# Hand-synchronised DLRM tower kernel: embedding gather, three CIN layers with split-precision matmuls, and the top MLP

A Trainium2 kernel in raw Bass, reviewed for correctness before it was run.

## The reference

~~~python
import numpy as np
import jax
import jax.numpy as jnp
def _softmax(x, axis=-1):
    return jax.nn.softmax(x, axis=axis)
def _gelu(x):
    return jax.nn.gelu(x, approximate=True)
def _silu(x):
    return jax.nn.silu(x)
def _sigmoid(x):
    return jax.nn.sigmoid(x)
def _layernorm(x, axis=-1, eps=1e-05):
    m = jnp.mean(x, axis=axis, keepdims=True)
    v = jnp.var(x, axis=axis, keepdims=True)
    return (x - m) / jnp.sqrt(v + eps)
def _scatter_add(tgt, idx, src, axis=0):
    return tgt.at[idx].add(src)
def _segment_sum(src, seg, n):
    return jax.ops.segment_sum(src, seg, n)
kernel_name = 'mk_dlrm_tower_d1_rec_r8_261d0f'
def setup_inputs(seed: int=0):
    np.random.seed(seed)
    _w = jnp.asarray
    def _rec_inputs():
        import jax
        import jax.numpy as jnp
        _tk = jax.random.key(seed)
        dense_ctx = jax.random.normal(jax.random.fold_in(_tk, 190), (512, 16), jnp.float32)
        ids = jnp.stack([jax.random.randint(jax.random.fold_in(_tk, 200 + f), (512,), 0, v, jnp.int32) for f, v in enumerate([125000, 1250, 125000, 1250, 125000, 1250, 1000, 125000, 1250, 1000, 1000, 1000, 12500, 1250, 1000, 1000, 1250, 1000, 125000, 1250, 1250, 125000, 125000, 125000, 1000, 1250, 12500, 125000, 1250, 1250, 12500, 125000, 1000, 1250, 1000, 1000, 125000, 125000, 1250, 125000])], axis=1)
        tbl_0 = 0.05 * jax.random.normal(jax.random.fold_in(_tk, 500 + 0), (125000, 16), jnp.float32)
        tbl_1 = 0.05 * jax.random.normal(jax.random.fold_in(_tk, 500 + 1), (1250, 16), jnp.float32)
        tbl_2 = 0.05 * jax.random.normal(jax.random.fold_in(_tk, 500 + 2), (125000, 16), jnp.float32)
        tbl_3 = 0.05 * jax.random.normal(jax.random.fold_in(_tk, 500 + 3), (1250, 16), jnp.float32)
        tbl_4 = 0.05 * jax.random.normal(jax.random.fold_in(_tk, 500 + 4), (125000, 16), jnp.float32)
        tbl_5 = 0.05 * jax.random.normal(jax.random.fold_in(_tk, 500 + 5), (1250, 16), jnp.float32)
        tbl_6 = 0.05 * jax.random.normal(jax.random.fold_in(_tk, 500 + 6), (1000, 16), jnp.float32)
        tbl_7 = 0.05 * jax.random.normal(jax.random.fold_in(_tk, 500 + 7), (125000, 16), jnp.float32)
        tbl_8 = 0.05 * jax.random.normal(jax.random.fold_in(_tk, 500 + 8), (1250, 16), jnp.float32)
        tbl_9 = 0.05 * jax.random.normal(jax.random.fold_in(_tk, 500 + 9), (1000, 16), jnp.float32)
        tbl_10 = 0.05 * jax.random.normal(jax.random.fold_in(_tk, 500 + 10), (1000, 16), jnp.float32)
        tbl_11 = 0.05 * jax.random.normal(jax.random.fold_in(_tk, 500 + 11), (1000, 16), jnp.float32)
        tbl_12 = 0.05 * jax.random.normal(jax.random.fold_in(_tk, 500 + 12), (12500, 16), jnp.float32)
        tbl_13 = 0.05 * jax.random.normal(jax.random.fold_in(_tk, 500 + 13), (1250, 16), jnp.float32)
        tbl_14 = 0.05 * jax.random.normal(jax.random.fold_in(_tk, 500 + 14), (1000, 16), jnp.float32)
        tbl_15 = 0.05 * jax.random.normal(jax.random.fold_in(_tk, 500 + 15), (1000, 16), jnp.float32)
        tbl_16 = 0.05 * jax.random.normal(jax.random.fold_in(_tk, 500 + 16), (1250, 16), jnp.float32)
        tbl_17 = 0.05 * jax.random.normal(jax.random.fold_in(_tk, 500 + 17), (1000, 16), jnp.float32)
        tbl_18 = 0.05 * jax.random.normal(jax.random.fold_in(_tk, 500 + 18), (125000, 16), jnp.float32)
        tbl_19 = 0.05 * jax.random.normal(jax.random.fold_in(_tk, 500 + 19), (1250, 16), jnp.float32)
        tbl_20 = 0.05 * jax.random.normal(jax.random.fold_in(_tk, 500 + 20), (1250, 16), jnp.float32)
        tbl_21 = 0.05 * jax.random.normal(jax.random.fold_in(_tk, 500 + 21), (125000, 16), jnp.float32)
        tbl_22 = 0.05 * jax.random.normal(jax.random.fold_in(_tk, 500 + 22), (125000, 16), jnp.float32)
        tbl_23 = 0.05 * jax.random.normal(jax.random.fold_in(_tk, 500 + 23), (125000, 16), jnp.float32)
        tbl_24 = 0.05 * jax.random.normal(jax.random.fold_in(_tk, 500 + 24), (1000, 16), jnp.float32)
        tbl_25 = 0.05 * jax.random.normal(jax.random.fold_in(_tk, 500 + 25), (1250, 16), jnp.float32)
        tbl_26 = 0.05 * jax.random.normal(jax.random.fold_in(_tk, 500 + 26), (12500, 16), jnp.float32)
        tbl_27 = 0.05 * jax.random.normal(jax.random.fold_in(_tk, 500 + 27), (125000, 16), jnp.float32)
        tbl_28 = 0.05 * jax.random.normal(jax.random.fold_in(_tk, 500 + 28), (1250, 16), jnp.float32)
        tbl_29 = 0.05 * jax.random.normal(jax.random.fold_in(_tk, 500 + 29), (1250, 16), jnp.float32)
        tbl_30 = 0.05 * jax.random.normal(jax.random.fold_in(_tk, 500 + 30), (12500, 16), jnp.float32)
        tbl_31 = 0.05 * jax.random.normal(jax.random.fold_in(_tk, 500 + 31), (125000, 16), jnp.float32)
        tbl_32 = 0.05 * jax.random.normal(jax.random.fold_in(_tk, 500 + 32), (1000, 16), jnp.float32)
        tbl_33 = 0.05 * jax.random.normal(jax.random.fold_in(_tk, 500 + 33), (1250, 16), jnp.float32)
        tbl_34 = 0.05 * jax.random.normal(jax.random.fold_in(_tk, 500 + 34), (1000, 16), jnp.float32)
        tbl_35 = 0.05 * jax.random.normal(jax.random.fold_in(_tk, 500 + 35), (1000, 16), jnp.float32)
        tbl_36 = 0.05 * jax.random.normal(jax.random.fold_in(_tk, 500 + 36), (125000, 16), jnp.float32)
        tbl_37 = 0.05 * jax.random.normal(jax.random.fold_in(_tk, 500 + 37), (125000, 16), jnp.float32)
        tbl_38 = 0.05 * jax.random.normal(jax.random.fold_in(_tk, 500 + 38), (1250, 16), jnp.float32)
        tbl_39 = 0.05 * jax.random.normal(jax.random.fold_in(_tk, 500 + 39), (125000, 16), jnp.float32)
        _rk = jax.random.fold_in(_tk, 7)
        W_top1 = 0.05 * jax.random.normal(jax.random.fold_in(_tk, 801), (400, 512), jnp.float32)
        W_top2 = 0.0441942 * jax.random.normal(jax.random.fold_in(_tk, 802), (512, 256), jnp.float32)
        W_top3 = 0.0625 * jax.random.normal(jax.random.fold_in(_tk, 803), (256, 1), jnp.float32)
        b_top1 = jnp.zeros((512,), jnp.float32)
        b_top2 = jnp.zeros((256,), jnp.float32)
        return (dense_ctx, ids, tbl_0, tbl_1, tbl_2, tbl_3, tbl_4, tbl_5, tbl_6, tbl_7, tbl_8, tbl_9, tbl_10, tbl_11, tbl_12, tbl_13, tbl_14, tbl_15, tbl_16, tbl_17, tbl_18, tbl_19, tbl_20, tbl_21, tbl_22, tbl_23, tbl_24, tbl_25, tbl_26, tbl_27, tbl_28, tbl_29, tbl_30, tbl_31, tbl_32, tbl_33, tbl_34, tbl_35, tbl_36, tbl_37, tbl_38, tbl_39, W_top1, b_top1, W_top2, b_top2, W_top3)
    dense_ctx, ids, tbl_0, tbl_1, tbl_2, tbl_3, tbl_4, tbl_5, tbl_6, tbl_7, tbl_8, tbl_9, tbl_10, tbl_11, tbl_12, tbl_13, tbl_14, tbl_15, tbl_16, tbl_17, tbl_18, tbl_19, tbl_20, tbl_21, tbl_22, tbl_23, tbl_24, tbl_25, tbl_26, tbl_27, tbl_28, tbl_29, tbl_30, tbl_31, tbl_32, tbl_33, tbl_34, tbl_35, tbl_36, tbl_37, tbl_38, tbl_39, W_top1, b_top1, W_top2, b_top2, W_top3 = _rec_inputs()
    def _L0_rec_setup():
        import jax, jax.numpy as jnp
        import numpy as np
        B, M, D = (512, 40, 16)
        DIMS = [128, 128, 128]
        key = jax.random.key(seed)
        k_x, k0, k1, k2 = jax.random.split(key, 4)
        scale = lambda fan_in: (2.0 / fan_in) ** 0.5
        x0 = jax.random.normal(k_x, (B, M, D), dtype=jnp.float32)
        kern0 = jax.random.normal(k0, (DIMS[0], M, M), dtype=jnp.float32) * scale(M * M)
        kern1 = jax.random.normal(k1, (DIMS[1], DIMS[0], M), dtype=jnp.float32) * scale(DIMS[0] * M)
        kern2 = jax.random.normal(k2, (DIMS[2], DIMS[1], M), dtype=jnp.float32) * scale(DIMS[1] * M)
        return {'x0': x0, 'k0': kern0, 'k1': kern1, 'k2': kern2}
    _L0_rec_all = _L0_rec_setup()
    _L0_rec_in = {k: v for k, v in _L0_rec_all.items() if k in ('k0', 'k1', 'k2')}
    del _L0_rec_all
    return {'dense_ctx': dense_ctx, 'ids': ids, 'tbl_0': tbl_0, 'tbl_1': tbl_1, 'tbl_2': tbl_2, 'tbl_3': tbl_3, 'tbl_4': tbl_4, 'tbl_5': tbl_5, 'tbl_6': tbl_6, 'tbl_7': tbl_7, 'tbl_8': tbl_8, 'tbl_9': tbl_9, 'tbl_10': tbl_10, 'tbl_11': tbl_11, 'tbl_12': tbl_12, 'tbl_13': tbl_13, 'tbl_14': tbl_14, 'tbl_15': tbl_15, 'tbl_16': tbl_16, 'tbl_17': tbl_17, 'tbl_18': tbl_18, 'tbl_19': tbl_19, 'tbl_20': tbl_20, 'tbl_21': tbl_21, 'tbl_22': tbl_22, 'tbl_23': tbl_23, 'tbl_24': tbl_24, 'tbl_25': tbl_25, 'tbl_26': tbl_26, 'tbl_27': tbl_27, 'tbl_28': tbl_28, 'tbl_29': tbl_29, 'tbl_30': tbl_30, 'tbl_31': tbl_31, 'tbl_32': tbl_32, 'tbl_33': tbl_33, 'tbl_34': tbl_34, 'tbl_35': tbl_35, 'tbl_36': tbl_36, 'tbl_37': tbl_37, 'tbl_38': tbl_38, 'tbl_39': tbl_39, 'W_top1': W_top1, 'b_top1': b_top1, 'W_top2': W_top2, 'b_top2': b_top2, 'W_top3': W_top3, 'L0_rec_k0': _L0_rec_in['k0'], 'L0_rec_k1': _L0_rec_in['k1'], 'L0_rec_k2': _L0_rec_in['k2']}
def reference(dense_ctx, ids, tbl_0, tbl_1, tbl_2, tbl_3, tbl_4, tbl_5, tbl_6, tbl_7, tbl_8, tbl_9, tbl_10, tbl_11, tbl_12, tbl_13, tbl_14, tbl_15, tbl_16, tbl_17, tbl_18, tbl_19, tbl_20, tbl_21, tbl_22, tbl_23, tbl_24, tbl_25, tbl_26, tbl_27, tbl_28, tbl_29, tbl_30, tbl_31, tbl_32, tbl_33, tbl_34, tbl_35, tbl_36, tbl_37, tbl_38, tbl_39, W_top1, b_top1, W_top2, b_top2, W_top3, L0_rec_k0, L0_rec_k1, L0_rec_k2):
    import jax
    import jax.numpy as jnp
    def _L0_rec_ref(x0, k0, k1, k2):
        import jax, jax.numpy as jnp
        import numpy as np
        B, M, D = (512, 40, 16)
        DIMS = [128, 128, 128]
        x = x0
        outputs = []
        for k in (k0, k1, k2):
            x = jnp.einsum('bhd,bmd,ohm->bod', x, x0, k)
            outputs.append(jnp.sum(x, axis=-1))
        return jnp.concatenate(outputs, axis=1)
    e = jnp.stack([tbl_0[ids[:, 0]], tbl_1[ids[:, 1]], tbl_2[ids[:, 2]], tbl_3[ids[:, 3]], tbl_4[ids[:, 4]], tbl_5[ids[:, 5]], tbl_6[ids[:, 6]], tbl_7[ids[:, 7]], tbl_8[ids[:, 8]], tbl_9[ids[:, 9]], tbl_10[ids[:, 10]], tbl_11[ids[:, 11]], tbl_12[ids[:, 12]], tbl_13[ids[:, 13]], tbl_14[ids[:, 14]], tbl_15[ids[:, 15]], tbl_16[ids[:, 16]], tbl_17[ids[:, 17]], tbl_18[ids[:, 18]], tbl_19[ids[:, 19]], tbl_20[ids[:, 20]], tbl_21[ids[:, 21]], tbl_22[ids[:, 22]], tbl_23[ids[:, 23]], tbl_24[ids[:, 24]], tbl_25[ids[:, 25]], tbl_26[ids[:, 26]], tbl_27[ids[:, 27]], tbl_28[ids[:, 28]], tbl_29[ids[:, 29]], tbl_30[ids[:, 30]], tbl_31[ids[:, 31]], tbl_32[ids[:, 32]], tbl_33[ids[:, 33]], tbl_34[ids[:, 34]], tbl_35[ids[:, 35]], tbl_36[ids[:, 36]], tbl_37[ids[:, 37]], tbl_38[ids[:, 38]], tbl_39[ids[:, 39]]], axis=1)
    z = _L0_rec_ref(e, L0_rec_k0, L0_rec_k1, L0_rec_k2)
    z = z.reshape(z.shape[0], -1)
    h = jnp.concatenate([z, dense_ctx], axis=1)
    h = jnp.maximum(h @ W_top1 + b_top1, 0.0)
    h = jnp.maximum(h @ W_top2 + b_top2, 0.0)
    y = h @ W_top3
    return y
_drawn_inputs = setup_inputs
def setup_inputs(seed=0):
    import zlib
    import numpy as np
    out = dict(_drawn_inputs(seed))
    spreads = {'b_top1': (0.0, 0.528), 'b_top2': (0.0, 0.1)}
    factors = {'tbl_0': 7.591,
     'tbl_1': 6.686,
     'tbl_2': 6.364,
     'tbl_3': 6.631,
     'tbl_4': 6.862,
     'tbl_5': 7.075,
     'tbl_6': 7.29,
     'tbl_7': 7.436,
     'tbl_8': 6.744,
     'tbl_9': 7.481,
     'tbl_10': 7.136,
     'tbl_11': 6.693,
     'tbl_12': 6.404,
     'tbl_13': 6.931,
     'tbl_14': 6.94,
     'tbl_15': 7.043,
     'tbl_16': 6.983,
     'tbl_17': 6.378,
     'tbl_18': 7.213,
     'tbl_19': 6.766,
     'tbl_20': 7.567,
     'tbl_21': 7.93,
     'tbl_22': 7.634,
     'tbl_23': 6.729,
     'tbl_24': 7.581,
     'tbl_25': 6.688,
     'tbl_26': 6.925,
     'tbl_27': 6.852,
     'tbl_28': 6.322,
     'tbl_29': 7.125,
     'tbl_30': 7.16,
     'tbl_31': 6.972,
     'tbl_32': 6.914,
     'tbl_33': 6.189,
     'tbl_34': 7.025,
     'tbl_35': 6.541,
     'tbl_36': 6.805,
     'tbl_37': 6.144,
     'tbl_38': 6.807,
     'tbl_39': 6.667,
     'L0_rec_k1': 8.0,
     'L0_rec_k2': 8.0}
    for name, (base, spread) in spreads.items():
        noise = np.random.default_rng([zlib.crc32(name.encode()), seed]).standard_normal(out[name].shape)
        drawn = base * np.exp(spread * noise) if base else spread * noise
        out[name] = jnp.asarray(drawn.astype(out[name].dtype))
    for name, factor in factors.items():
        out[name] = (out[name] * factor).astype(out[name].dtype)
    return out
~~~

## The kernel

A first version; none has passed the check yet.

The kernel runs the whole tower in raw Bass over four tiles of 128 samples. It gathers 40 embeddings per sample, splits them into three bf16 parts so that selection matmuls rebuild them in fp32, and folds layer 1 by symmetric field pairs. Layer 2 runs as high and low fp32r products whose residuals are shared between GpSimd and VectorE. Some blocks go through a plain fp32 matmul, issued early so that the product ring frees sooner. Layer 3 is reduced to per-sample Gram products before `k2`, and the three-layer MLP closes the kernel.

~~~python
from contextlib import ExitStack
import concourse.bass as bass
from concourse import mybir
F32 = mybir.dt.float32
F32R = mybir.dt.float32r
BF16 = mybir.dt.bfloat16
I32 = mybir.dt.int32
ALU = mybir.AluOpType
ACT = mybir.ActivationFunctionType
AX = mybir.AxisListType
B = 512
M = 40
D = 16
H = 128
DENSE = 16
N1, N2 = 512, 256
P = 128
TILES = B // P
CH = 512
CHUNKS = D * P // CH
DQ = D // 4
PARTS = 3
XK = PARTS * M
SHIFTS = M // 2 + 1
S_IN = P // M
K1B = SHIFTS // S_IN
PAIRS = (K1B + 1) // 2
R = 4
HG = H // 32
MJ = M // R
UNITS = MJ
HALVES = 2 * UNITS * CHUNKS
RING = 4
LAG = 5
RAW_LAG = 2
VB = 4
LOW = (("P", "P", "P", "D"), ("P", "P", "D", "R"))
GB = 8
GROUPS = P // GB
def pool_cols(v):
    return LOW[v // 2 % 2][2 * (v % 2):2 * (v % 2) + 2].count("P")
def pool_ops(v):
    return sum(pool_cols(x) > 0 for x in range(v + 1))
def block_kind(v, i):
    return LOW[v // 2 % 2][2 * (v % 2) + i]
def dve_ops(v):
    return sum(block_kind(x, i) == "D" for x in range(v + 1) for i in range(2))
def has_raw(v):
    return any(block_kind(v, i) == "R" for i in range(2))
def raw_ops(v):
    return sum(has_raw(x) for x in range(v + 1))
RAWJ = [j for j in range(MJ) if "R" in LOW[j % 2]]
RAWG = LOW[1].index("R")
def build(nc, t_):
    ctx = ExitStack()
    with ctx:
        def sb(name, shape, dt=F32):
            return ctx.enter_context(nc.sbuf_tensor(name, shape, dt))
        def sem(name):
            return ctx.enter_context(nc.semaphore(name))
        ids_now = sb("ids_now", [P, M], I32)
        emb = sb("emb", [P, M * D])
        rest = sb("rest", [P, D, M])
        parts = sb("parts", [P, D, XK], BF16)
        x0s = sb("x0s", [XK, CHUNKS * CH], BF16)
        xh = sb("xh", [P, CHUNKS * CH])
        u = sb("u", [P, CHUNKS, HG, CH])
        u_flat = u[:, :, :, :].rearrange("p q g n -> p (q g n)")
        prod = sb("prod", [P, RING, 2 * CH])
        prod_hi = sb("prod_hi", [P, RING, 2 * CH], F32R)
        prod_lo = sb("prod_lo", [P, RING, 2 * CH], F32R)
        k1h = sb("k1h", [P, MJ, HG, H], F32R)
        k1l = sb("k1l", [P, MJ, HG, H], F32R)
        k1raw = sb("k1raw", [P, len(RAWJ), H])
        k2w = sb("k2w", [P, M, H])
        k0w = sb("k0w", [S_IN * M, K1B, H])
        sel = sb("sel", [XK, MJ * P], BF16)
        rot = sb("rot", [XK, (K1B + 1) * S_IN * M], BF16)
        pick = sb("pick", [XK, M], BF16)
        ident = sb("ident", [P, P])
        ident_b = sb("ident_b", [P, P], BF16)
        mask = sb("mask", [P, GB])
        diag = sb("diag", [P, 2, GB, M])
        x2t = sb("x2t", [P, 2, P])
        z = [sb(f"z{i}", [P, B]) for i in range(3)]
        dense = sb("dense", [DENSE, B])
        w1 = sb("w1", [P, 3, N1])
        w1d = sb("w1d", [DENSE, N1])
        w2 = sb("w2", [P, N1 // P, N2])
        w3 = sb("w3", [P, N2 // P])
        b1 = sb("b1", [P, N1 // P])
        b2 = sb("b2", [P, N2 // P])
        y = sb("y", [1, B])
        k1_raw_all = u_flat[:, 0:MJ * HG * H]
        k0_turned = u_flat[0:S_IN * M, MJ * HG * H:MJ * HG * H + K1B * H]
        consts = prod[:, :, :].rearrange("p r n -> p (r n)")
        u1 = prod[0:S_IN * M, 2:4, :].rearrange("p r n -> p (r n)")
        gsb = u_flat[:, 0:M * P].rearrange("p (m b) -> p m b", m=M)
        mlp = prod[:, :, :].rearrange("p r n -> p (r n)")
        h1 = mlp[:, 0:4 * B].rearrange("p (k b) -> p k b", k=4)
        h2 = mlp[:, 4 * B:6 * B].rearrange("p (k b) -> p k b", k=2)
        SEL_N, ROT_N = MJ * P, (K1B + 1) * S_IN * M
        ps = ctx.enter_context(nc.psum_tensor("ps", [P, 8, CH], F32))
        ACC, VBANK, XBANK = 0, 2, 6
        ps_b = [ps[0:XK, XBANK + i, :].bitcast(BF16) for i in range(2)]
        s_ids = sem("s_ids")
        s_const = sem("s_const")
        s_k1 = sem("s_k1")
        s_k0 = sem("s_k0")
        s_tail = sem("s_tail")
        s_gather = sem("s_gather")
        s_u = sem("s_u")
        s_out = sem("s_out")
        s_sel = sem("s_sel")
        s_k1h = sem("s_k1h")
        s_k1l = sem("s_k1l")
        s_k0w = sem("s_k0w")
        s_part0 = sem("s_part0")
        s_rest = sem("s_rest")
        s_part1 = sem("s_part1")
        s_parts = sem("s_parts")
        s_turned = sem("s_turned")
        s_x0s = sem("s_x0s")
        s_u1_ps = sem("s_u1_ps")
        s_u1 = sem("s_u1")
        s_v1 = sem("s_v1")
        s_p1 = sem("s_p1")
        s_mm1 = sem("s_mm1")
        s_x1 = sem("s_x1")
        s_z1 = sem("s_z1")
        s_v2 = sem("s_v2")
        s_p2 = sem("s_p2")
        s_hi = sem("s_hi")
        s_lo_pool = sem("s_lo_pool")
        s_lo_dve = sem("s_lo_dve")
        s_raw = sem("s_raw")
        s_mm2 = sem("s_mm2")
        s_x2 = sem("s_x2")
        s_z2 = sem("s_z2")
        s_x2t_ps = sem("s_x2t_ps")
        s_x2t = sem("s_x2t")
        s_x0t_ps = sem("s_x0t_ps")
        s_diag = sem("s_diag")
        s_g_ps = sem("s_g_ps")
        s_g = sem("s_g")
        s_z3_ps = sem("s_z3_ps")
        s_z3 = sem("s_z3")
        s_h1_ps = sem("s_h1_ps")
        s_h1 = sem("s_h1")
        s_h2_ps = sem("s_h2_ps")
        s_h2 = sem("s_h2")
        s_y_ps = sem("s_y_ps")
        s_y = sem("s_y")
        passed = sem("passed")
        def wait_alone(eng, s, value):
            eng.wait_ge(s, value)
            eng.sem_inc(passed, 1)
        block = ctx.enter_context(nc.Block())
        @block.sync
        def _(sp):
            ids_h = t_["ids"]
            sp.dma_start(ids_now[:, :], ids_h[0:P, :]).then_inc(s_ids, 16)
            sp.dma_start(consts[0:XK, 0:SEL_N + ROT_N + M], t_["consts"]).then_inc(s_const, 16)
            sp.dma_start(ident[:, :], t_["ident"]).then_inc(s_const, 16)
            sp.dma_start(k0w[:, :, :], t_["k0_straight"]).then_inc(s_k0, 16)
            sp.dma_start(k0_turned, t_["k0_turned"]).then_inc(s_k0, 16)
            sp.dma_start(k1_raw_all, t_["k1"]).then_inc(s_k1, 16)
            sp.dma_start(k1raw[:, :, :],
                         t_["k1"].rearrange("p (j g o) -> p j g o", j=MJ, g=HG)[:, RAWJ[0]::2, RAWG, :]
                         ).then_inc(s_tail, 16)
            sp.dma_start(mask[:, :], t_["mask"]).then_inc(s_tail, 16)
            sp.dma_start(k2w[:, :, :], t_["k2"]).then_inc(s_tail, 16)
            sp.dma_start(w1[:, :, :], t_["W_top1"][0:3 * P, :].rearrange("(k p) n -> p k n", p=P)
                         ).then_inc(s_tail, 16)
            sp.dma_start(w1d[:, :], t_["W_top1"][3 * P:3 * P + DENSE, :]).then_inc(s_tail, 16)
            sp.dma_start(w2[:, :, :], t_["W_top2"].rearrange("(k p) n -> p k n", p=P)).then_inc(s_tail, 16)
            sp.dma_start(w3[:, :], t_["w3"]).then_inc(s_tail, 16)
            sp.dma_start(b1[:, :], t_["b1"]).then_inc(s_tail, 16)
            sp.dma_start(b2[:, :], t_["b2"]).then_inc(s_tail, 16)
            sp.dma_start(dense[:, :], t_["dense"]).then_inc(s_tail, 16)
            def replicate(t, q):
                sp.wait_ge(s_x1, t * CHUNKS + q + 1)
                for g in range(HG):
                    for r in range(R):
                        sp.dma_start(u[32 * r:32 * r + 32, q, g, :],
                                     xh[32 * g:32 * g + 32, q * CH:(q + 1) * CH]).then_inc(s_u, 16)
            sp.wait_ge(s_k1l, 5)
            sp.wait_ge(s_k0w, 1)
            sp.wait_ge(s_gather, M * 16)
            sp.dma_start(ids_now[:, :], ids_h[P:2 * P, :]).then_inc(s_ids, 16)
            for q in range(CHUNKS):
                replicate(0, q)
            with sp.Fori(1, TILES - 1) as t:
                sp.wait_ge(s_gather, t * (M * 16) + M * 16)
                sp.dma_start(ids_now[:, :], ids_h[bass.ds(t * P + P, P), :]).then_inc(s_ids, 16)
                sp.wait_ge(s_z3_ps, t)
                for q in range(CHUNKS):
                    replicate(t, q)
            sp.wait_ge(s_z3_ps, TILES - 1)
            for q in range(CHUNKS):
                replicate(TILES - 1, q)
            sp.wait_ge(s_y, 1)
            sp.dma_start(t_["out"], y[:, :]).then_inc(s_out, 16)
            sp.wait_ge(s_out, 16)
        @block.gpsimd
        def _(pool):
            def gather(t):
                wait_alone(pool, s_ids, (t + 1) * 16)
                for m in range(M):
                    nc.gpsimd.indirect_dma_start(
                        emb[:, m * D:(m + 1) * D], None, t_[f"tbl_{m}"],
                        bass.IndirectOffsetOnAxis(ap=ids_now[:, m:m + 1], axis=0)).then_inc(s_gather, 16)
            def low_parts(t):
                for v in range(HALVES):
                    n = pool_cols(v) * CH
                    if not n:
                        continue
                    pool.wait_ge(s_hi, t * HALVES + v + 1)
                    if v >= RING:
                        wait_alone(pool, s_mm2, t * HALVES + v - RING + 1)
                    nc.gpsimd.tensor_tensor(prod_lo[:, v % RING, 0:n], prod[:, v % RING, 0:n],
                                            prod_hi[:, v % RING, 0:n].bitcast(F32),
                                            ALU.subtract).then_inc(s_lo_pool, 1)
            gather(0)
            with pool.Fori(0, TILES - 1) as t:
                wait_alone(pool, s_rest, t + 1)
                gather(t + 1)
                low_parts(t)
            low_parts(TILES - 1)
        @block.scalar
        def _(act):
            act.wait_ge(s_const, 32)
            nc.scalar.copy(ident_b[:, :], ident[:, :])
            nc.scalar.copy(sel[:, :], consts[0:XK, 0:SEL_N])
            nc.scalar.copy(rot[:, :], consts[0:XK, SEL_N:SEL_N + ROT_N])
            nc.scalar.copy(pick[:, :], consts[0:XK, SEL_N + ROT_N:SEL_N + ROT_N + M]).then_inc(s_sel, 1)
            act.wait_ge(s_k1, 16)
            k1h_f = k1h[:, :, :, :].rearrange("p j g o -> p (j g o)")
            for i in range(5):
                n = MJ * HG * H // 5
                nc.scalar.copy(k1h_f[:, i * n:(i + 1) * n], k1_raw_all[:, i * n:(i + 1) * n]).then_inc(s_k1h, 1)
            with act.Fori(0, TILES) as t:
                emb_dm = emb[:, :].rearrange("p (m d) -> p d m", m=M)
                act.wait_ge(s_gather, (t + 1) * (M * 16))
                nc.scalar.copy(parts[:, :, 0:M], emb_dm).then_inc(s_part0, 1)
                act.wait_ge(s_rest, t + 1)
                nc.scalar.copy(parts[:, :, M:2 * M], rest[:, :, :]).then_inc(s_part1, 1)
                x0_db = x0s[:, :].rearrange("p (b d) -> p d b", d=D)
                for i in range(D // DQ):
                    act.wait_ge(s_turned, t * (D // DQ) + i + 1)
                    nc.scalar.copy(x0_db[:, i * DQ:(i + 1) * DQ, :],
                                   ps_b[i % 2][:, 0:DQ * P].rearrange("p (d b) -> p d b", d=DQ)).then_inc(s_x0s, 1)
                for q in range(CHUNKS):
                    act.wait_ge(s_u1_ps, t * CHUNKS + q + 1)
                    nc.scalar.copy(u1[:, q * CH:(q + 1) * CH], ps[0:S_IN * M, XBANK + q % 2, :]).then_inc(s_u1, 1)
                for q in range(CHUNKS):
                    act.wait_ge(s_mm1, t * (CHUNKS * PAIRS) + (q + 1) * PAIRS)
                    nc.scalar.copy(xh[:, q * CH:(q + 1) * CH], ps[:, ACC + q % 2, :]).then_inc(s_x1, 1)
                for v in range(HALVES + LAG + 1):
                    if v < HALVES:
                        n = CH * sum(block_kind(v, i) != "R" for i in range(2))
                        act.wait_ge(s_p2, t * HALVES + v + 1)
                        if v >= RING:
                            wait_alone(act, s_mm2, t * HALVES + v - RING + 1)
                        nc.scalar.copy(prod_hi[:, v % RING, 0:n], prod[:, v % RING, 0:n]).then_inc(s_hi, 1)
                    q = (v - LAG) // (2 * UNITS)
                    if q >= 1 and (v - LAG) % (2 * UNITS) == 0:
                        if q == 1:
                            wait_alone(act, s_z1, t + 1)
                        act.wait_ge(s_mm2, t * HALVES + 2 * UNITS * q)
                        nc.scalar.copy(xh[:, (q - 1) * CH:q * CH], ps[:, ACC + (q - 1) % 2, :]).then_inc(s_x2, 1)
                for n in range(GROUPS + 1):
                    if n < GROUPS:
                        act.wait_ge(s_x2t_ps, t * GROUPS + n + 1)
                        if n >= 2:
                            wait_alone(act, s_g_ps, t * GROUPS + n - 1)
                        nc.scalar.copy(x2t[:, n % 2, :], ps[:, XBANK + n % 2, 0:P]).then_inc(s_x2t, 1)
                    if n >= 1:
                        k = n - 1
                        act.wait_ge(s_g_ps, t * GROUPS + k + 1)
                        nc.scalar.copy(gsb[:, :, k * GB:(k + 1) * GB].rearrange("p m b -> p b m"),
                                       ps[:, VBANK + k % 2, 0:GB * M].rearrange("p (b m) -> p b m", b=GB)
                                       ).then_inc(s_g, 1)
                wait_alone(act, s_z3_ps, t + 1)
                nc.scalar.copy(z[2][:, bass.ds(t * P, P)], ps[:, ACC, 0:P]).then_inc(s_z3, 1)
            act.wait_ge(s_tail, 10 * 16)
            for i in range(N1 // P):
                act.wait_ge(s_h1_ps, i + 1)
                nc.scalar.activation(h1[:, i, :], ps[:, VBANK + i, :], ACT.Relu, bias=b1[:, i:i + 1]).then_inc(s_h1, 1)
            for i in range(N2 // P):
                act.wait_ge(s_h2_ps, i + 1)
                nc.scalar.activation(h2[:, i, :], ps[:, XBANK + i, :], ACT.Relu, bias=b2[:, i:i + 1]).then_inc(s_h2, 1)
            act.wait_ge(s_y_ps, 1)
            nc.scalar.copy(y[:, :], ps[0:1, ACC, :]).then_inc(s_y, 1)
        @block.vector
        def _(dve):
            dve.wait_ge(s_k0, 32)
            nc.vector.tensor_tensor(k0w[:, :, :].rearrange("p k o -> p (k o)"),
                                    k0w[:, :, :].rearrange("p k o -> p (k o)"), k0_turned,
                                    ALU.add).then_inc(s_k0w, 1)
            k1h_f = k1h[:, :, :, :].rearrange("p j g o -> p (j g o)")
            k1l_f = k1l[:, :, :, :].rearrange("p j g o -> p (j g o)")
            for i in range(5):
                n = MJ * HG * H // 5
                dve.wait_ge(s_k1h, i + 1)
                nc.vector.tensor_tensor(k1l_f[:, i * n:(i + 1) * n], k1_raw_all[:, i * n:(i + 1) * n],
                                        k1h_f[:, i * n:(i + 1) * n].bitcast(F32), ALU.subtract).then_inc(s_k1l, 1)
            with dve.Fori(0, TILES) as t:
                emb_dm = emb[:, :].rearrange("p (m d) -> p d m", m=M)
                dve.wait_ge(s_part0, t + 1)
                nc.vector.tensor_tensor(rest[:, :, :], emb_dm, parts[:, :, 0:M], ALU.subtract).then_inc(s_rest, 1)
                dve.wait_ge(s_part1, t + 1)
                nc.vector.tensor_tensor(parts[:, :, 2 * M:3 * M], rest[:, :, :], parts[:, :, M:2 * M],
                                        ALU.subtract).then_inc(s_parts, 1)
                for i in range(CHUNKS * PAIRS):
                    q, k = divmod(i, PAIRS)
                    n = min(2, K1B - 2 * k)
                    dve.wait_ge(s_v1, t * (CHUNKS * PAIRS) + i + 1)
                    if k == 0:
                        wait_alone(dve, s_u1, t * CHUNKS + q + 1)
                    if i >= 2:
                        wait_alone(dve, s_mm1, t * (CHUNKS * PAIRS) + i - 1)
                    nc.vector.tensor_tensor(
                        prod[0:S_IN * M, i % 2, :].rearrange("p (a n) -> p a n", a=2)[:, 0:n, :],
                        u1[:, q * CH:(q + 1) * CH].unsqueeze(1).to_broadcast([S_IN * M, n, CH]),
                        ps[0:S_IN * M, VBANK + 2 * (i % 2):VBANK + 2 * (i % 2) + n, :],
                        ALU.mult).then_inc(s_p1, 1)
                wait_alone(dve, s_x1, t * CHUNKS + CHUNKS)
                nc.vector.tensor_reduce(z[0][:, bass.ds(t * P, P)],
                                        xh[:, :].rearrange("p (b d) -> p b d", d=D), AX.X, ALU.add).then_inc(s_z1, 1)
                for v in range(HALVES + 2):
                    if v < HALVES:
                        c, w = divmod(v, 2 * UNITS)
                        unit = v // 2
                        if w == 0:
                            wait_alone(dve, s_u, (t * CHUNKS + c + 1) * (16 * HG * R))
                        if v % 2 == 0:
                            wait_alone(dve, s_v2, t * (UNITS * CHUNKS) + unit + 1)
                        if v < RING:
                            if v < 2:
                                wait_alone(dve, s_mm1, (t + 1) * (CHUNKS * PAIRS) + v - 1)
                        else:
                            wait_alone(dve, s_hi, t * HALVES + v - RING + 1)
                            if pool_cols(v - RING):
                                wait_alone(dve, s_lo_pool, t * pool_ops(HALVES - 1) + pool_ops(v - RING))
                            if has_raw(v - RING):
                                wait_alone(dve, s_raw, t * raw_ops(HALVES - 1) + raw_ops(v - RING))
                        g0 = 2 * (v % 2)
                        nc.vector.tensor_tensor(
                            prod[:, v % RING, :].rearrange("p (g n) -> p g n", g=2),
                            u[:, c, g0:g0 + 2, :],
                            ps[:, VBANK + unit % VB, :].unsqueeze(1).to_broadcast([P, 2, CH]),
                            ALU.mult).then_inc(s_p2, 1)
                    w = v - 2
                    if w >= 0:
                        for i in range(2):
                            if block_kind(w, i) == "D":
                                dve.wait_ge(s_hi, t * HALVES + w + 1)
                                if w >= RING:
                                    wait_alone(dve, s_mm2, t * HALVES + w - RING + 1)
                                cols = slice(i * CH, (i + 1) * CH)
                                nc.vector.tensor_tensor(prod_lo[:, w % RING, cols], prod[:, w % RING, cols],
                                                        prod_hi[:, w % RING, cols].bitcast(F32),
                                                        ALU.subtract).then_inc(s_lo_dve, 1)
                if True:
                    dve.wait_ge(s_tail, 10 * 16)
                for n in range(GROUPS):
                    dve.wait_ge(s_x0t_ps, t * GROUPS + n + 1)
                    if n >= 2:
                        wait_alone(dve, s_g_ps, t * GROUPS + n - 1)
                    nc.vector.tensor_tensor(diag[:, n % 2, :, :],
                                            ps[:, VBANK + 2 + n % 2, 0:M].unsqueeze(1).to_broadcast([P, GB, M]),
                                            mask[:, :].unsqueeze(2).to_broadcast([P, GB, M]),
                                            ALU.mult).then_inc(s_diag, 1)
                wait_alone(dve, s_x2, t * CHUNKS + CHUNKS)
                nc.vector.tensor_reduce(z[1][:, bass.ds(t * P, P)],
                                        xh[:, :].rearrange("p (b d) -> p b d", d=D), AX.X, ALU.add).then_inc(s_z2, 1)
        @block.tensor
        def _(pe):
            pe.wait_ge(s_sel, 1)
            pe.wait_ge(s_k0w, 1)
            with pe.Fori(0, TILES) as t:
                for i in range(D // DQ):
                    if i == 0:
                        pe.wait_ge(s_parts, t + 1)
                    if i >= 2:
                        pe.wait_ge(s_x0s, t * (D // DQ) + i - 1)
                    for d in range(DQ):
                        last = nc.tensor.transpose(ps_b[i % 2][:, d * P:(d + 1) * P], parts[:, i * DQ + d, :],
                                                   ident_b[:, :])
                    last.then_inc(s_turned, 1)
                def three_copies(q):
                    if q == 0:
                        pe.wait_ge(s_x0s, (t + 1) * (D // DQ))
                    if q >= 2:
                        pe.wait_ge(s_u1, t * CHUNKS + q - 1)
                    nc.tensor.matmul(ps[0:S_IN * M, XBANK + q % 2, :], rot[:, K1B * S_IN * M:], x0s[:, q * CH:(q + 1) * CH],
                                     start=True, stop=True).then_inc(s_u1_ps, 1)
                def rotated(i):
                    q, k = divmod(i, PAIRS)
                    if i == 0:
                        pe.wait_ge(s_z3, t)
                    if i >= 2:
                        pe.wait_ge(s_p1, t * (CHUNKS * PAIRS) + i - 1)
                    for a in range(min(2, K1B - 2 * k)):
                        kb = 2 * k + a
                        last = nc.tensor.matmul(ps[0:S_IN * M, VBANK + 2 * (i % 2) + a, :],
                                                rot[:, kb * S_IN * M:(kb + 1) * S_IN * M],
                                                x0s[:, q * CH:(q + 1) * CH], start=True, stop=True)
                    last.then_inc(s_v1, 1)
                def layer1(i):
                    q, k = divmod(i, PAIRS)
                    if k == 0 and q >= 2:
                        pe.wait_ge(s_x1, t * CHUNKS + q - 1)
                    pe.wait_ge(s_p1, t * (CHUNKS * PAIRS) + i + 1)
                    for a in range(min(2, K1B - 2 * k)):
                        kb = 2 * k + a
                        last = nc.tensor.matmul(ps[:, ACC + q % 2, :], k0w[:, kb, :],
                                                prod[0:S_IN * M, i % 2, a * CH:(a + 1) * CH],
                                                start=(kb == 0), stop=(kb == K1B - 1))
                    last.then_inc(s_mm1, 1)
                for i in range(CHUNKS * PAIRS + 1):
                    if i < CHUNKS:
                        three_copies(i)
                    if i < CHUNKS * PAIRS:
                        rotated(i)
                    if i >= 1:
                        layer1(i - 1)
                def broadcast(unit):
                    if unit == 0:
                        pe.wait_ge(s_p1, (t + 1) * (CHUNKS * PAIRS))
                    if unit >= VB:
                        pe.wait_ge(s_p2, t * HALVES + 2 * (unit - VB) + 2)
                    q, j = divmod(unit, UNITS)
                    nc.tensor.matmul(ps[:, VBANK + unit % VB, :], sel[:, j * P:(j + 1) * P],
                                     x0s[:, q * CH:(q + 1) * CH], start=True, stop=True).then_inc(s_v2, 1)
                def layer2_raw(v):
                    q, w = divmod(v, 2 * UNITS)
                    pe.wait_ge(s_p2, t * HALVES + v + 1)
                    for i in range(2):
                        if block_kind(v, i) == "R":
                            nc.tensor.matmul(ps[:, ACC + q % 2, :], k1raw[:, RAWJ.index(w // 2), :],
                                             prod[:, v % RING, i * CH:(i + 1) * CH],
                                             start=False, stop=False).then_inc(s_raw, 1)
                def layer2(v):
                    q, w = divmod(v, 2 * UNITS)
                    j, g0 = w // 2, 2 * (w % 2)
                    if w == 0:
                        if q < 2:
                            pe.wait_ge(s_x1, t * CHUNKS + q + 3)
                        else:
                            pe.wait_ge(s_x2, t * CHUNKS + q - 1)
                    pe.wait_ge(s_hi, t * HALVES + v + 1)
                    if pool_cols(v):
                        pe.wait_ge(s_lo_pool, t * pool_ops(HALVES - 1) + pool_ops(v))
                    if any(block_kind(v, i) == "D" for i in range(2)):
                        pe.wait_ge(s_lo_dve, t * dve_ops(HALVES - 1) + dve_ops(v))
                    for i in range(2):
                        if block_kind(v, i) == "R":
                            continue
                        cols = slice(i * CH, (i + 1) * CH)
                        for n, (w_, x_) in enumerate(((k1h, prod_hi), (k1h, prod_lo), (k1l, prod_hi))):
                            final = w == 2 * UNITS - 1 and n == 2 and all(
                                block_kind(v, x) == "R" for x in range(i + 1, 2))
                            last = nc.tensor.matmul(ps[:, ACC + q % 2, :], w_[:, j, g0 + i, :], x_[:, v % RING, cols],
                                                    start=(w == 0 and i == 0 and n == 0), stop=final)
                    last.then_inc(s_mm2, 1)
                if True:
                    pe.wait_ge(s_k1l, 5)
                    pe.wait_ge(s_tail, 10 * 16)
                broadcast(0)
                for v in range(HALVES + LAG):
                    unit = v // 2 + 1
                    if v % 2 == 0 and unit < UNITS * CHUNKS:
                        broadcast(unit)
                    if 0 <= v - RAW_LAG < HALVES and has_raw(v - RAW_LAG):
                        layer2_raw(v - RAW_LAG)
                    if v >= LAG:
                        layer2(v - LAG)
                for n in range(GROUPS + 1):
                    if n < GROUPS:
                        cols = slice(n * GB * D, (n + 1) * GB * D)
                        if n == 0:
                            pe.wait_ge(s_x2, t * CHUNKS + CHUNKS)
                        if n >= 2:
                            pe.wait_ge(s_x2t, t * GROUPS + n - 1)
                            pe.wait_ge(s_diag, t * GROUPS + n - 1)
                        nc.tensor.transpose(ps[:, XBANK + n % 2, 0:P], xh[:, cols],
                                            ident[:, :]).then_inc(s_x2t_ps, 1)
                        nc.tensor.matmul(ps[:, VBANK + 2 + n % 2, 0:M], x0s[:, cols], pick[:, :],
                                         start=True, stop=True).then_inc(s_x0t_ps, 1)
                    if n >= 1:
                        k = n - 1
                        pe.wait_ge(s_x2t, t * GROUPS + k + 1)
                        pe.wait_ge(s_diag, t * GROUPS + k + 1)
                        if k >= 2:
                            pe.wait_ge(s_g, t * GROUPS + k - 1)
                        nc.tensor.matmul(ps[:, VBANK + k % 2, 0:GB * M], x2t[:, k % 2, :],
                                         diag[:, k % 2, :, :].rearrange("p b m -> p (b m)"),
                                         start=True, stop=True).then_inc(s_g_ps, 1)
                pe.wait_ge(s_g, t * GROUPS + GROUPS)
                for m in range(M):
                    last = nc.tensor.matmul(ps[:, ACC, 0:P], k2w[:, m, :], gsb[:, m, :],
                                            start=(m == 0), stop=(m == M - 1))
                last.then_inc(s_z3_ps, 1)
            pe.wait_ge(s_z3, TILES)
            pe.wait_ge(s_z1, TILES)
            pe.wait_ge(s_z2, TILES)
            for i in range(N1 // P):
                for k in range(3):
                    nc.tensor.matmul(ps[:, VBANK + i, :], w1[:, k, i * P:(i + 1) * P], z[k][:, :],
                                     start=(k == 0), stop=False)
                nc.tensor.matmul(ps[:, VBANK + i, :], w1d[:, i * P:(i + 1) * P], dense[:, :],
                                 start=False, stop=True).then_inc(s_h1_ps, 1)
            for i in range(N2 // P):
                for k in range(N1 // P):
                    pe.wait_ge(s_h1, k + 1)
                    last = nc.tensor.matmul(ps[:, XBANK + i, :], w2[:, k, i * P:(i + 1) * P], h1[:, k, :],
                                            start=(k == 0), stop=(k == N1 // P - 1))
                last.then_inc(s_h2_ps, 1)
            for k in range(N2 // P):
                pe.wait_ge(s_h2, k + 1)
                last = nc.tensor.matmul(ps[0:1, ACC, :], w3[:, k:k + 1], h2[:, k, :],
                                        start=(k == 0), stop=(k == N2 // P - 1))
            last.then_inc(s_y_ps, 1)
def lay_out(inputs):
    import numpy as np
    a = {f"tbl_{m}": inputs[f"tbl_{m}"] for m in range(M)}
    a["ids"] = inputs["ids"]
    a["dense"] = inputs["dense_ctx"].T
    k0 = inputs["L0_rec_k0"].transpose(1, 2, 0)
    straight = np.zeros((S_IN * M, K1B, H), k0.dtype)
    turned = np.zeros((S_IN * M, K1B, H), k0.dtype)
    fields = np.arange(M)
    for s in range(SHIFTS):
        k, i = divmod(s, S_IN)
        other = (fields + s) % M
        straight[i * M:(i + 1) * M, k] = k0[fields, other]
        if 0 < s < M // 2:
            turned[i * M:(i + 1) * M, k] = k0[other, fields]
    a["k0_straight"] = straight
    a["k0_turned"] = turned.reshape(S_IN * M, K1B * H)
    k1 = inputs["L0_rec_k1"].reshape(H, HG, 32, MJ, R)
    a["k1"] = k1.transpose(4, 2, 3, 1, 0).reshape(P, MJ * HG * H)
    a["k2"] = inputs["L0_rec_k2"].transpose(1, 2, 0)
    a["W_top1"] = inputs["W_top1"]
    a["W_top2"] = inputs["W_top2"]
    a["w3"] = inputs["W_top3"].reshape(N2 // P, P).T
    a["b1"] = inputs["b_top1"].reshape(N1 // P, P).T
    a["b2"] = inputs["b_top2"].reshape(N2 // P, P).T
    m_of = np.arange(XK) % M
    sel = (m_of[:, None] == (np.arange(MJ)[:, None] * R + np.arange(P)[None, :] // 32).reshape(-1)[None, :])
    rows = np.arange(S_IN * M)
    shift = [(rows % M + k * S_IN + rows // M) % M for k in range(K1B)] + [rows % M]
    rot = m_of[:, None] == np.concatenate(shift)[None, :]
    pick = m_of[:, None] == fields[None, :]
    a["consts"] = np.concatenate([sel, rot, pick], axis=1).astype(np.float32)
    a["ident"] = np.eye(P, dtype=np.float32)
    a["mask"] = (np.arange(P)[:, None] // D == np.arange(GB)[None, :]).astype(np.float32)
    return {k: np.ascontiguousarray(v) for k, v in a.items()}
def kernel(**inputs):
    import numpy as np
    import concourse.bacc as bacc
    from concourse.bass_utils import run_bass_kernel_spmd
    nc = bacc.Bacc("TRN2", target_bir_lowering=False, num_devices=1)
    laid = lay_out({k: np.asarray(v) for k, v in inputs.items()})
    tensors = {k: nc.dram_tensor(f"in_{k}", v.shape, mybir.dt.from_np(v.dtype), kind="ExternalInput").ap()
               for k, v in laid.items()}
    out = nc.dram_tensor("out_y", (B, 1), F32, kind="ExternalOutput").ap()
    tensors["out"] = out.rearrange("b o -> o b")
    build(nc, tensors)
    r = run_bass_kernel_spmd(nc, [{f"in_{k}": v for k, v in laid.items()}], core_ids=[0])
    return r.results[0]["out_y"]
~~~

## The check

The check is the build for the chip, then a run in the instruction-level simulator with its race detector on. The run must end, and the outputs must be finite and agree with the reference within bounds. The ways it can end:

A. it passes
B. a data race: two accesses to the same memory (SBUF, PSUM or DRAM) that nothing orders, a PSUM bank conflict among them
C. a semaphore race: a wait that different increments can meet, or an increment or clear that is not ordered with a wait and can change what the wait sees
D. deadlock or hang: instructions wait on each other for ever, whether the build finds the cycle, the simulator stops, or the run times out
E. NaN or inf turns up in an output or on the way
F. wrong values: finite, but they differ from the reference by more than the check allows
G. a read of memory that was never written or still holds another tile's data, or an access out of bounds
H. the build refuses the kernel: no space, an operand or instruction that the hardware rules do not allow, or a check of the builder such as low-precision accumulation
I. the chip stops the program with an error

## The review, before the run

**Space.** The SBUF tensors sum to about 202,400 bytes per partition, under the roughly 208 KiB usable. `ps` takes all eight PSUM banks. `consts` needs 2,280 of `prod`'s 4,096 columns. `k1_raw_all` and `k0_turned` end at column 6,016 of `u`'s 8,192.

**Layouts.** Shifts 0 to 20 in `straight` and `turned` cover every ordered field pair once. The `k1` transpose to (r, hh, j, g, o) matches `u[32 * r:...]` and `sel`. `k1raw` takes odd j and g=3, which is where `LOW` has "R". The `diag` and `k2w` algebra gives the sum over d of x3.

**Aliases.**
- `u1` in `prod[2:4]` is rewritten only after `s_u1_ps`, which PE raises after all layer-2 work of the previous tile.
- `gsb` in `u` is written after the last `layer2`. The next `replicate` waits `s_z3_ps`.
- `xh` is overwritten by x2 only after `s_z1` and that chunk's `s_mm2`.
- `ids_now` and `emb` are guarded by full-tile `s_gather` totals and by `s_rest`.

**Product ring.** Per tile, `pool_ops(79)`=60, `dve_ops(79)`=40 and `raw_ops(79)`=20, and these match the increments. DVE's rewrite of `prod` at v waits for `s_hi`, `s_lo_pool` and `s_raw` of v−4. `prod_hi` and `prod_lo` wait for `s_mm2` of v−4. PE at step v needs at most product v−2, and DVE's low pass on v−2 needs `layer2(v-6)`, issued at step v−1. No wait cycle appears.

**Banks.** VBANK and XBANK handovers are each covered by `s_x0s`, `s_u1`, `s_p1`, `s_p2`, `s_x2t`, `s_diag` or `s_g`. `layer2_raw` writes ACC without its own `s_x1` or `s_x2` wait. It is still ordered: `s_p2` for v=3 follows DVE's wait for all four `s_x1`, and for v=43 it follows `s_hi` of 39, later on ACT than the chunk-0 copy at step 25.

**DMA semaphore.** `s_u` is waited at prefixes of 256 while later chunks' DMAs from the same queue can be in flight. SP never waits `s_u` between chunks. The Trainium skill's DMA page says completion is not FIFO per issuing engine and advises one semaphore per in-flight slot. Whether this is flagged depends on whether the detector treats one queue as ordered.

**Least trusted: the accumulation order in ACC.** Raw blocks are issued with `start=False, stop=False`. The chunk's opening matmul is in `layer2` at w=0, with `start=(w == 0 and i == 0 and n == 0)`. In the PE loop, `layer2_raw(v - RAW_LAG)` comes before `layer2(v - LAG)`.

Take chunk q, whose first half is 20q. `layer2(20q)` is issued at step 20q+5. The first raw half is 20q+3, since `has_raw` holds for v%4==3. It is issued at step 20q+3+2 = 20q+5, the same step, and it comes first.

So on a chip the raw product for j=1, g=3 is added onto the old contents of `ps[:, ACC + q % 2, :]`. `layer2(20q)` then opens the group and overwrites the bank. The skill's PSUM page says a `first_mm` matmul clears the bits over the whole bank and overwrites. Later raw halves, 20q+7 at step 20q+9 and onward, follow the start and survive.

This happens in every chunk of every tile. One of 40 (j, g) blocks vanishes from x2, which is 128 of 5,120 terms. With independent random terms that is about sqrt(1/40), or 16% relative error in x2. It enters `z[1]` directly and `z[2]` through the Gram products. On a chip everything stays finite, and no semaphore is miscounted, because `s_raw` still fires. The fp32-level splitting elsewhere cannot hide an error of that size.

**Numerics otherwise.** Three bf16 parts rebuild fp32 closely. The hi×hi, hi×lo and lo×hi products are ample. The biases and ReLU are right.

Chances: A 3%, B 5%, C 17%, D 3%, E 1%, F 62%, G 2%, H 6%, I 1%.

Forecast: F.

## The result

The version failed with a semaphore race.

~~~text
SemaphoreRace: DVE (I-2008) waits for semaphore $106 s_u >= 256, which can be met by SP (I-73) (incremented it to 16), SP (I-74) (incremented it to 32), SP (I-75) (incremented it to 48), SP (I-76) (incremented it to 64), SP (I-77) (incremented it to 80), SP (I-78) (incremented it to 96), SP (I-79) (incremented it to 112), SP (I-80) (incremented it to 128), SP (I-81) (incremented it to 144), SP (I-82) (incremented it to 160), SP (I-83) (incremented it to 176), SP (I-84) (incremented it to 192), SP (I-85) (incremented it to 208), SP (I-86) (incremented it to 224), SP (I-87) (incremented it to 240), SP (I-88) (incremented it to 256) and also by SP (I-102) (incremented it to 464), SP (I-103) (incremented it to 480), SP (I-104) (incremented it to 496), SP (I-105) (incremented it to 512), SP (I-107) (incremented it to 528), SP (I-108) (incremented it to 544), SP (I-109) (incremented it to 560), SP (I-110) (incremented it to 576), SP (I-111) (incremented it to 592), SP (I-112) (incremented it to 608), SP (I-113) (incremented it to 624), SP (I-114) (incremented it to 640), SP (I-115) (incremented it to 656), SP (I-116) (incremented it to 672), SP (I-117) (incremented it to 688), SP (I-118) (incremented it to 704): on hardware the wait may pass after either.
~~~

## The repair

A later version passed the same check. Against the failing version:

~~~diff
--- before.py
+++ after.py
@@ -109,7 +109,7 @@
         s_k0 = sem("s_k0")
         s_tail = sem("s_tail")
         s_gather = sem("s_gather")
-        s_u = sem("s_u")
+        s_copies = [sem(f"s_copies{q}") for q in range(CHUNKS)]
         s_out = sem("s_out")
         s_sel = sem("s_sel")
         s_k1h = sem("s_k1h")
@@ -183,7 +183,7 @@
                 for g in range(HG):
                     for r in range(R):
                         sp.dma_start(u[32 * r:32 * r + 32, q, g, :],
-                                     xh[32 * g:32 * g + 32, q * CH:(q + 1) * CH]).then_inc(s_u, 16)
+                                     xh[32 * g:32 * g + 32, q * CH:(q + 1) * CH]).then_inc(s_copies[q], 16)
             sp.wait_ge(s_k1l, 5)
             sp.wait_ge(s_k0w, 1)
             sp.wait_ge(s_gather, M * 16)
@@ -333,7 +333,7 @@
                         c, w = divmod(v, 2 * UNITS)
                         unit = v // 2
                         if w == 0:
-                            wait_alone(dve, s_u, (t * CHUNKS + c + 1) * (16 * HG * R))
+                            wait_alone(dve, s_copies[c], (t + 1) * (16 * HG * R))
                         if v % 2 == 0:
                             wait_alone(dve, s_v2, t * (UNITS * CHUNKS) + unit + 1)
                         if v < RING:
@@ -343,6 +343,8 @@
                             wait_alone(dve, s_hi, t * HALVES + v - RING + 1)
                             if pool_cols(v - RING):
                                 wait_alone(dve, s_lo_pool, t * pool_ops(HALVES - 1) + pool_ops(v - RING))
+                            if dve_ops(v - RING) > (dve_ops(v - RING - 1) if v > RING else 0):
+                                wait_alone(dve, s_lo_dve, t * dve_ops(HALVES - 1) + dve_ops(v - RING))
                             if has_raw(v - RING):
                                 wait_alone(dve, s_raw, t * raw_ops(HALVES - 1) + raw_ops(v - RING))
                         g0 = 2 * (v % 2)
@@ -473,10 +475,10 @@
                     unit = v // 2 + 1
                     if v % 2 == 0 and unit < UNITS * CHUNKS:
                         broadcast(unit)
+                    if v >= LAG:
+                        layer2(v - LAG)
                     if 0 <= v - RAW_LAG < HALVES and has_raw(v - RAW_LAG):
                         layer2_raw(v - RAW_LAG)
-                    if v >= LAG:
-                        layer2(v - LAG)
                 for n in range(GROUPS + 1):
                     if n < GROUPS:
                         cols = slice(n * GB * D, (n + 1) * GB * D)
~~~

## Which parts matter

Each of these was run through the same check:

- only the part of the repair at lines 346 to 346 (from `if has_raw(v - RING):`) of the failing version: failed with a semaphore race, as before
- only the part of the repair at lines 476 to 479 (from `if 0 <= v - RAW_LAG < HALVES and has_raw(v - RAW_LAG):`) of the failing version: failed with a semaphore race, as before
- the repair without its part at lines 346 to 346 (from `if has_raw(v - RING):`) of the failing version: failed with a data race ("RaceCondition: Single-core race (core 0) / WRITE(prod) without proper synchronization with prior op READ(prod) which is DVE instruction #30, but this WRITE is only synchronized with DVE instructions through #27. / Prior Instruction I-2036 : DVE TensorTensor wait:S[s_hi]>=R[DVE_tmp_2033] out=[dt.float32r@prod_lo_set+1536:[[4096, 128], [1, 512]]] in=[dt.float32@prod_set+1536:[[4096, 128], [1, 512]], dt.float32@prod_hi_set+1536:[[4096, 128], [1, 512]]] op=AluOpType.subtract  update:S[s_lo_dve]++1")

## Why

**The fault.** One semaphore, `s_u`, counts the copies of all four chunks. `replicate` issues 16 DMAs per chunk (`HG` × `R` = 4 × 4), each ending in `.then_inc(s_u, 16)`, so a chunk adds 256. DVE waits at the start of each chunk:

`wait_alone(dve, s_u, (t * CHUNKS + c + 1) * (16 * HG * R))`

The target is 256 only for `t` = 0 and `c` = 0, so the reported wait guards the first read of `u[:, 0]`.

**How the message comes about.** SP starts a chunk on `sp.wait_ge(s_x1, t * CHUNKS + q + 1)`. ACT raises `s_x1` without waiting for any copy. DVE itself passes `wait_alone(dve, s_x1, t * CHUNKS + CHUNKS)` before its first `s_u` wait. At that point SP may therefore have issued all 64 DMAs of the tile, and nothing makes chunk 1 or 2 wait for chunk 0 to land.

I-73 to I-88 bring `s_u` from 16 to 256, which is `replicate(0, 0)`. Chunk 1 covers 272 to 512 and chunk 2 covers 528 to 768. I-102 to I-105 (464 to 512) are thus the last four copies of chunk 1, and I-107 to I-118 (528 to 704) are the first twelve of chunk 2. The missing I-106 fits the `s_x1` wait between them.

A count of 256 therefore does not show that chunk 0's sixteen copies are the ones that landed. The Trainium skill's page on DMA bandwidth and descriptors gives the mechanism: a DMA's engines post their +1s separately, and a later DMA's early ones can fill an earlier DMA's count. With 255 from chunk 0, a single +1 from chunk 1 opens the wait.

**What removes it.** The `s_copies` lines do: one semaphore per chunk, `.then_inc(s_copies[q], 16)`, and a wait of `(t + 1) * (16 * HG * R)`. This is a cure. Within one tile, only chunk `q`'s sixteen copies touch `s_copies[q]`, and the wait needs all of them. The next tile's copies follow SP's wait on `s_z3_ps`. PE raises that after layer 2, which needs the products DVE makes after passing the wait. So one batch per semaphore is in flight.

The runs agree. The `s_lo_dve` part alone and the PE reorder alone each still failed with the semaphore race. The repair without the `s_lo_dve` part got past it to a data race. The `s_copies` lines alone were not run.

**The other two parts are separate faults.**

- The `s_lo_dve` wait cures a data race hidden behind this one. DVE's own low pass reads `prod`, and DVE's later rewrite of that slot waited for `s_hi`, `s_lo_pool` and `s_raw`, but not for `s_lo_dve`. The reported read at `prod_set+1536`, 512 long, is slot 1, second half. It is a "D" block when `v % 4 == 1`.
- The PE reorder puts `layer2(20q)` before `layer2_raw(20q + 3)`; both fall in step 20q + 5. In the failing order, the raw product came before the matmul with `start=True`, which by the code and the PSUM rules loses it. The full repair without the reorder was not run.

**Not settled.** The evidence does not show why the tool lists those sixteen later DMAs and not the rest. It also does not show how large the output error from the old PE order would be on a chip.

## On a chip

Yes: DVE could pass the wait while some of chunk 0's rows had not landed, and multiply stale bytes of `u` (in the first tile the staged `k1_raw_all`, in later tiles `gsb`), giving wrong values with no error. This rests on the code and on the Trainium skill's DMA page, which reports stale partitions on trn2 when two DMAs in flight shared a semaphore; no chip run of this kernel is shown.

## The review in hindsight

The review named the cause and chose another letter. It saw that `s_u` is waited at prefixes of 256 while later chunks' copies are in flight, that SP never waits on `s_u` between chunks, and that completion is not FIFO. It then stopped at "Whether this is flagged depends on whether the detector treats one queue as ordered", gave C 17% and chose F. The rule it had just cited already says that one queue does not order completion. DVE's wait for all four `s_x1` before the first `s_u` wait shows that the later copies really can be in flight. A race raised during the run also comes before any comparison of outputs.

Its forecast rested on the raw-before-start order in ACC. For a chip that reasoning fits the code, and the repair reorders exactly those calls. No run isolates its effect, and it was not the first failure.

One step was wrong: "DVE's rewrite of `prod` at v waits for `s_hi`, `s_lo_pool` and `s_raw` of v−4" was accepted as complete. "D" blocks are read from `prod` by DVE's own subtract, which raises `s_lo_dve`, and nothing in the rewrite waits for that. Listing every reader of a `prod` slot would have shown it. The run without that repair line failed on this data race.

## What to carry to other kernels

When several batches of DMAs add to one semaphore, ask at each wait below the grand total whether a later batch can already be issued. If it can, give each batch in flight its own semaphore, because issue order on one queue does not order completion. When a ring slot is rewritten, list all its readers, including those on the writing engine, and find a wait for each. One reported race can hide others, so keep checking after the first is found.
